# Filler matmuls on TensorE between staged waits for the last gather group of each odd tile

A Trainium2 kernel in raw Bass, reviewed for correctness before it was run.

## The reference

~~~python
import numpy as np
import jax
import jax.numpy as jnp
def _softmax(x, axis=-1):
    return jax.nn.softmax(x, axis=axis)
def _gelu(x):
    return jax.nn.gelu(x, approximate=True)
def _silu(x):
    return jax.nn.silu(x)
def _sigmoid(x):
    return jax.nn.sigmoid(x)
def _layernorm(x, axis=-1, eps=1e-05):
    m = jnp.mean(x, axis=axis, keepdims=True)
    v = jnp.var(x, axis=axis, keepdims=True)
    return (x - m) / jnp.sqrt(v + eps)
def _scatter_add(tgt, idx, src, axis=0):
    return tgt.at[idx].add(src)
def _segment_sum(src, seg, n):
    return jax.ops.segment_sum(src, seg, n)
kernel_name = 'mk_dlrm_tower_d1_rec_r8_9914cb'
def setup_inputs(seed: int=0):
    np.random.seed(seed)
    _w = jnp.asarray
    def _rec_inputs():
        import jax
        import jax.numpy as jnp
        _tk = jax.random.key(seed)
        ids = jnp.stack([jax.random.randint(jax.random.fold_in(_tk, 200 + f), (512,), 0, v, jnp.int32) for f, v in enumerate([1250, 12500, 1250, 1000, 1250, 1250, 125000, 12500, 1250, 1000, 1000, 1250, 1000, 12500, 12500, 12500, 12500, 1250, 12500, 12500, 1250, 1250, 1000, 1250, 1250, 1000])], axis=1)
        tbl_0 = 0.05 * jax.random.normal(jax.random.fold_in(_tk, 500 + 0), (1250, 128), jnp.float32)
        tbl_1 = 0.05 * jax.random.normal(jax.random.fold_in(_tk, 500 + 1), (12500, 128), jnp.float32)
        tbl_2 = 0.05 * jax.random.normal(jax.random.fold_in(_tk, 500 + 2), (1250, 128), jnp.float32)
        tbl_3 = 0.05 * jax.random.normal(jax.random.fold_in(_tk, 500 + 3), (1000, 128), jnp.float32)
        tbl_4 = 0.05 * jax.random.normal(jax.random.fold_in(_tk, 500 + 4), (1250, 128), jnp.float32)
        tbl_5 = 0.05 * jax.random.normal(jax.random.fold_in(_tk, 500 + 5), (1250, 128), jnp.float32)
        tbl_6 = 0.05 * jax.random.normal(jax.random.fold_in(_tk, 500 + 6), (125000, 128), jnp.float32)
        tbl_7 = 0.05 * jax.random.normal(jax.random.fold_in(_tk, 500 + 7), (12500, 128), jnp.float32)
        tbl_8 = 0.05 * jax.random.normal(jax.random.fold_in(_tk, 500 + 8), (1250, 128), jnp.float32)
        tbl_9 = 0.05 * jax.random.normal(jax.random.fold_in(_tk, 500 + 9), (1000, 128), jnp.float32)
        tbl_10 = 0.05 * jax.random.normal(jax.random.fold_in(_tk, 500 + 10), (1000, 128), jnp.float32)
        tbl_11 = 0.05 * jax.random.normal(jax.random.fold_in(_tk, 500 + 11), (1250, 128), jnp.float32)
        tbl_12 = 0.05 * jax.random.normal(jax.random.fold_in(_tk, 500 + 12), (1000, 128), jnp.float32)
        tbl_13 = 0.05 * jax.random.normal(jax.random.fold_in(_tk, 500 + 13), (12500, 128), jnp.float32)
        tbl_14 = 0.05 * jax.random.normal(jax.random.fold_in(_tk, 500 + 14), (12500, 128), jnp.float32)
        tbl_15 = 0.05 * jax.random.normal(jax.random.fold_in(_tk, 500 + 15), (12500, 128), jnp.float32)
        tbl_16 = 0.05 * jax.random.normal(jax.random.fold_in(_tk, 500 + 16), (12500, 128), jnp.float32)
        tbl_17 = 0.05 * jax.random.normal(jax.random.fold_in(_tk, 500 + 17), (1250, 128), jnp.float32)
        tbl_18 = 0.05 * jax.random.normal(jax.random.fold_in(_tk, 500 + 18), (12500, 128), jnp.float32)
        tbl_19 = 0.05 * jax.random.normal(jax.random.fold_in(_tk, 500 + 19), (12500, 128), jnp.float32)
        tbl_20 = 0.05 * jax.random.normal(jax.random.fold_in(_tk, 500 + 20), (1250, 128), jnp.float32)
        tbl_21 = 0.05 * jax.random.normal(jax.random.fold_in(_tk, 500 + 21), (1250, 128), jnp.float32)
        tbl_22 = 0.05 * jax.random.normal(jax.random.fold_in(_tk, 500 + 22), (1000, 128), jnp.float32)
        tbl_23 = 0.05 * jax.random.normal(jax.random.fold_in(_tk, 500 + 23), (1250, 128), jnp.float32)
        tbl_24 = 0.05 * jax.random.normal(jax.random.fold_in(_tk, 500 + 24), (1250, 128), jnp.float32)
        tbl_25 = 0.05 * jax.random.normal(jax.random.fold_in(_tk, 500 + 25), (1000, 128), jnp.float32)
        _rk = jax.random.fold_in(_tk, 7)
        r_dense_x = -0.000514642 + 1.00011 * jax.random.normal(jax.random.fold_in(_rk, 101), (512, 128), jnp.float32)
        W_top1 = 0.0456912 * jax.random.normal(jax.random.fold_in(_tk, 801), (479, 512), jnp.float32)
        W_top2 = 0.0441942 * jax.random.normal(jax.random.fold_in(_tk, 802), (512, 256), jnp.float32)
        W_top3 = 0.0625 * jax.random.normal(jax.random.fold_in(_tk, 803), (256, 1), jnp.float32)
        b_top1 = jnp.zeros((512,), jnp.float32)
        b_top2 = jnp.zeros((256,), jnp.float32)
        return (r_dense_x, ids, tbl_0, tbl_1, tbl_2, tbl_3, tbl_4, tbl_5, tbl_6, tbl_7, tbl_8, tbl_9, tbl_10, tbl_11, tbl_12, tbl_13, tbl_14, tbl_15, tbl_16, tbl_17, tbl_18, tbl_19, tbl_20, tbl_21, tbl_22, tbl_23, tbl_24, tbl_25, W_top1, b_top1, W_top2, b_top2, W_top3)
    r_dense_x, ids, tbl_0, tbl_1, tbl_2, tbl_3, tbl_4, tbl_5, tbl_6, tbl_7, tbl_8, tbl_9, tbl_10, tbl_11, tbl_12, tbl_13, tbl_14, tbl_15, tbl_16, tbl_17, tbl_18, tbl_19, tbl_20, tbl_21, tbl_22, tbl_23, tbl_24, tbl_25, W_top1, b_top1, W_top2, b_top2, W_top3 = _rec_inputs()
    def _L0_rec_setup():
        import jax, jax.numpy as jnp
        import numpy as np
        F = 26
        D = 128
        B = 2048
        _TRIU_I, _TRIU_J = np.triu_indices(F + 1, k=1)
        _TRIU_I = jnp.asarray(_TRIU_I)
        _TRIU_J = jnp.asarray(_TRIU_J)
        key = jax.random.key(seed)
        k1, k2 = jax.random.split(key)
        sparse_x = jax.random.normal(k1, (B, F, D), dtype=jnp.float32)
        dense_x = jax.random.normal(k2, (B, D), dtype=jnp.float32)
        return {'sparse_x': sparse_x, 'dense_x': dense_x}
    _L0_rec_all = _L0_rec_setup()
    _L0_rec_in = {k: v for k, v in _L0_rec_all.items() if k in ()}
    del _L0_rec_all
    return {'r_dense_x': r_dense_x, 'ids': ids, 'tbl_0': tbl_0, 'tbl_1': tbl_1, 'tbl_2': tbl_2, 'tbl_3': tbl_3, 'tbl_4': tbl_4, 'tbl_5': tbl_5, 'tbl_6': tbl_6, 'tbl_7': tbl_7, 'tbl_8': tbl_8, 'tbl_9': tbl_9, 'tbl_10': tbl_10, 'tbl_11': tbl_11, 'tbl_12': tbl_12, 'tbl_13': tbl_13, 'tbl_14': tbl_14, 'tbl_15': tbl_15, 'tbl_16': tbl_16, 'tbl_17': tbl_17, 'tbl_18': tbl_18, 'tbl_19': tbl_19, 'tbl_20': tbl_20, 'tbl_21': tbl_21, 'tbl_22': tbl_22, 'tbl_23': tbl_23, 'tbl_24': tbl_24, 'tbl_25': tbl_25, 'W_top1': W_top1, 'b_top1': b_top1, 'W_top2': W_top2, 'b_top2': b_top2, 'W_top3': W_top3}
def reference(r_dense_x, ids, tbl_0, tbl_1, tbl_2, tbl_3, tbl_4, tbl_5, tbl_6, tbl_7, tbl_8, tbl_9, tbl_10, tbl_11, tbl_12, tbl_13, tbl_14, tbl_15, tbl_16, tbl_17, tbl_18, tbl_19, tbl_20, tbl_21, tbl_22, tbl_23, tbl_24, tbl_25, W_top1, b_top1, W_top2, b_top2, W_top3):
    import jax
    import jax.numpy as jnp
    def _L0_rec_ref(sparse_x, dense_x):
        import jax, jax.numpy as jnp
        import numpy as np
        F = 26
        D = 128
        B = 2048
        _TRIU_I, _TRIU_J = np.triu_indices(F + 1, k=1)
        _TRIU_I = jnp.asarray(_TRIU_I)
        _TRIU_J = jnp.asarray(_TRIU_J)
        combined = jnp.concatenate([sparse_x, dense_x[:, None, :]], axis=1)
        interact = jnp.einsum('bfd,bgd->bfg', combined, combined)
        return interact[:, _TRIU_I, _TRIU_J]
    e = jnp.stack([tbl_0[ids[:, 0]], tbl_1[ids[:, 1]], tbl_2[ids[:, 2]], tbl_3[ids[:, 3]], tbl_4[ids[:, 4]], tbl_5[ids[:, 5]], tbl_6[ids[:, 6]], tbl_7[ids[:, 7]], tbl_8[ids[:, 8]], tbl_9[ids[:, 9]], tbl_10[ids[:, 10]], tbl_11[ids[:, 11]], tbl_12[ids[:, 12]], tbl_13[ids[:, 13]], tbl_14[ids[:, 14]], tbl_15[ids[:, 15]], tbl_16[ids[:, 16]], tbl_17[ids[:, 17]], tbl_18[ids[:, 18]], tbl_19[ids[:, 19]], tbl_20[ids[:, 20]], tbl_21[ids[:, 21]], tbl_22[ids[:, 22]], tbl_23[ids[:, 23]], tbl_24[ids[:, 24]], tbl_25[ids[:, 25]]], axis=1)
    z = _L0_rec_ref(e, r_dense_x)
    z = z.reshape(z.shape[0], -1)
    h = jnp.concatenate([z, r_dense_x], axis=1)
    h = jnp.maximum(h @ W_top1 + b_top1, 0.0)
    h = jnp.maximum(h @ W_top2 + b_top2, 0.0)
    y = h @ W_top3
    return y
_drawn_inputs = setup_inputs
def setup_inputs(seed=0):
    import zlib
    import numpy as np
    out = dict(_drawn_inputs(seed))
    spreads = {'b_top1': (0.0, 0.1), 'b_top2': (0.0, 0.1)}
    factors = {}
    for name, (base, spread) in spreads.items():
        noise = np.random.default_rng([zlib.crc32(name.encode()), seed]).standard_normal(out[name].shape)
        drawn = base * np.exp(spread * noise) if base else spread * noise
        out[name] = jnp.asarray(drawn.astype(out[name].dtype))
    for name, factor in factors.items():
        out[name] = (out[name] * factor).astype(out[name].dtype)
    return out
~~~

## The kernel before

This version passed the check below.

~~~python
from contextlib import ExitStack
import concourse.bass as bass
from concourse import mybir
F32 = mybir.dt.float32
F32R = mybir.dt.float32r
I32 = mybir.dt.int32
ALU = mybir.AluOpType
ACT = mybir.ActivationFunctionType
P = 128
TILES = 4
BATCH = TILES * P
FIELDS = 26
SLOTS = FIELDS + 1
D = 128
VOCAB = [1250, 12500, 1250, 1000, 1250, 1250, 125000, 12500, 1250, 1000, 1000, 1250, 1000,
         12500, 12500, 12500, 12500, 1250, 12500, 12500, 1250, 1250, 1000, 1250, 1250, 1000]
LOOK_FIELDS = [3, 9, 10, 12, 22, 25, 0, 2, 4, 5]
GATHER_FIELDS = [f for f in range(FIELDS) if f not in LOOK_FIELDS]
NL = len(LOOK_FIELDS)
NG = len(GATHER_FIELDS)
DENSE = NL
SLOT_FIELDS = LOOK_FIELDS + [FIELDS] + GATHER_FIELDS
CHUNKS = [-(-VOCAB[f] // P) for f in LOOK_FIELDS]
MAX_CHUNKS = max(CHUNKS)
CHUNK_KINDS = sorted(set(CHUNKS))
COUPLES = NL // 2
STEPS = [CHUNKS[2 * j] for j in range(COUPLES)]
STEP0 = [sum(STEPS[:j]) for j in range(COUPLES + 1)]
ACT_STEPS = [0, 1, 1, 1, 1]
DVE_STEPS = [STEPS[j] - ACT_STEPS[j] for j in range(COUPLES)]
DVE_STEP0 = [sum(DVE_STEPS[:j]) for j in range(COUPLES + 1)]
ACT_STEP0 = [sum(ACT_STEPS[:j]) for j in range(COUPLES + 1)]
RING = 8
WIDE_HELD = 2
HEAD = 4
assert all(CHUNKS[2 * j] == CHUNKS[2 * j + 1] for j in range(COUPLES))
assert STEPS[0] <= RING
ARENA = 68
PLACE = [0, 8, 16, 24, 32, 40, 48, 58, 0, 10]
FREED_BY = [None] * 8 + [0, 1]
for _i in range(8, NL):
    _last = max(f for f in range(8) if PLACE[f] < PLACE[_i] + CHUNKS[_i] and PLACE[_i] < PLACE[f] + CHUNKS[f])
    assert FREED_BY[_i] == _last // 2
HELD = 2
PASSES = TILES // HELD
GROUP = 4
NGROUPS = NG // GROUP
H1 = 512
H2 = 256
N1 = H1 // P
N2 = H2 // P
HALF = N1 // 2
JQ = P // 4
QB = JQ // 2
PACKS = [
    (16, 0, [(1, 0, 11), (0, 1, 16)]),
    (8, 0, [(1, 0, 8), (0, 1, 8)]),
    (4, 0, [(8, 8, 3), (1, 0, 4), (0, 1, 4)]),
    (24, 16, [(1, 0, 3), (0, 1, 8)]),
    (2, 0, [(4, 4, 6), (1, 0, 2), (0, 1, 2)]),
    (1, 0, [(2, 2, 13)]),
    (26, 24, [(0, 1, 2)]),
]
PACK_ENDS = [0, 2, 6]
DOTS = [(16, 11, 1), (4, 12, 3), (1, 3, len(PACKS))]
def pack_order():
    order = []
    for g0, f0, dims in PACKS:
        box = [(f0, g0)]
        for step_g, step_f, count in dims:
            box = [(f + n * step_f, g + n * step_g) for f, g in box for n in range(count)]
        order += box
    return order
PAIRS = SLOTS * (SLOTS - 1) // 2
assert sorted(pack_order()) == [(f, g) for f in range(SLOTS) for g in range(f + 1, SLOTS)]
PAIR_CHUNKS = -(-PAIRS // P)
def pack_count(dims):
    n = 1
    for _, _, count in dims:
        n *= count
    return n
for _c, _end in enumerate(PACK_ENDS):
    assert sum(pack_count(dims) for _, _, dims in PACKS[:_end + 1]) >= min(PAIRS, (_c + 1) * P)
def turn_index(t, g):
    return 1 + t * NGROUPS + g
def build(nc, ids_gather, ids_look, x, tables, looks, w1, b1, w2, b2, w3, out):
    with ExitStack() as ctx:
        def sb(name, shape, dt=F32):
            return ctx.enter_context(nc.sbuf_tensor(name, shape, dt))
        def sem(name):
            return ctx.enter_context(nc.semaphore(name))
        ident = sb("ident", [P, P])
        zeros = sb("zeros", [P, P])
        row_ids = sb("row_ids", [P, len(CHUNK_KINDS), MAX_CHUNKS])
        minus_ids = sb("minus_ids", [P, len(CHUNK_KINDS), MAX_CHUNKS])
        ids_rows = sb("ids_rows", [P, TILES * NG], I32)
        ids_wide = sb("ids_wide", [P, WIDE_HELD, 2 * BATCH], I32)
        with nc.sbuf_tensor("table", [P, ARENA, D], F32) as table:
            pass
        low = sb("low", [P, ARENA, D], F32R)
        high = sb("high", [P, ARENA, D], F32R)
        onehot = sb("onehot", [P, RING, 2 * BATCH], F32R)
        apart = sb("apart", [P, 2 * BATCH])
        rows = sb("rows", [P, HELD * NG, D])
        x_rows = sb("x_rows", [P, TILES, D])
        dense = sb("dense", [P, BATCH])
        vecs = sb("vecs", [P, HELD * P // 2, SLOTS, 2])
        known = sb("known", [P, (BATCH - HELD * P) // 2, NL + 1, 2])
        dots = sb("dots", [P, SLOTS, 32])
        pairs = sb("pairs", [P, PAIR_CHUNKS * P])
        pairs_t = sb("pairs_t", [P, PAIR_CHUNKS, P])
        w1_sb = sb("w1_sb", [P, PAIR_CHUNKS + 1, H1])
        w2_sb = sb("w2_sb", [P, N1, H2])
        w3_sb = sb("w3_sb", [P, N2])
        b1_sb = sb("b1_sb", [P, N1])
        b2_sb = sb("b2_sb", [P, N2])
        h1 = sb("h1", [P, N1, P])
        h2 = sb("h2", [P, N2, P])
        y = sb("y", [1, BATCH])
        turn_ps = ctx.enter_context(nc.psum_tensor("turn_ps", [P, 2, 512], F32))
        gram_ps = ctx.enter_context(nc.psum_tensor("gram_ps", [P, 2, 512], F32))
        look_ps = ctx.enter_context(nc.psum_tensor("look_ps", [P, 4, 512], F32))
        ids_landed = sem("ids_landed")
        wide_landed = [sem(f"wide_landed{j}") for j in range(COUPLES)]
        wide_first_landed = sem("wide_first_landed")
        table_first_landed = sem("table_first_landed")
        table_landed = [sem(f"table_landed{i}") for i in range(NL)]
        x_landed, w1_landed, w2_landed, small_landed = sem("x_landed"), sem("w1_landed"), sem("w2_landed"), sem("small_landed")
        rows_landed = [[sem(f"rows_landed{h}_{g}") for g in range(NGROUPS)] for h in range(HELD)]
        blank = sem("blank")
        consts_ready = sem("consts_ready")
        zeros_ready = sem("zeros_ready")
        high_ready = sem("high_ready")
        low_ready = sem("low_ready")
        hot_dve = sem("hot_dve")
        hot_act = sem("hot_act")
        hot_first = sem("hot_first")
        high_first = sem("high_first")
        low_first = sem("low_first")
        apart_ready = sem("apart_ready")
        minus_ready = sem("minus_ready")
        step_used = sem("step_used")
        look_saved = sem("look_saved")
        known_saved = sem("known_saved")
        last_look_saved = sem("last_look_saved")
        turned = sem("turned")
        turn_saved = sem("turn_saved")
        gram_done = sem("gram_done")
        dots_ready = sem("dots_ready")
        pairs_packed = sem("pairs_packed")
        pairs_turned = sem("pairs_turned")
        pairs_saved = [sem("pairs_saved_act"), sem("pairs_saved_dve")]
        h1_done = sem("h1_done")
        h1_saved = [sem("h1_saved_dve"), sem("h1_saved_act")]
        h2_done = sem("h2_done")
        h2_saved = [sem("h2_saved_dve"), sem("h2_saved_act")]
        y_done = sem("y_done")
        y_saved = sem("y_saved")
        out_landed = sem("out_landed")
        def part(arena, i):
            return arena[:, PLACE[i]:PLACE[i] + CHUNKS[i], :]
        def kind(j):
            return CHUNK_KINDS.index(STEPS[j])
        def h1_cols(n):
            return look_ps[:, 2 + n // HALF, (n % HALF) * P:(n % HALF + 1) * P]
        def turned_pairs(c):
            return look_ps[:, 1 - c % 2, (2 + c // 2) * P:(3 + c // 2) * P]
        def tile_vecs(t, slots):
            h = t % HELD
            return vecs[:, h * P // 2:(h + 1) * P // 2, slots, :]
        def head_part(arena):
            return arena[:, PLACE[0]:PLACE[0] + HEAD, :]
        def rest_part(arena):
            return arena[:, PLACE[0] + HEAD:PLACE[0] + CHUNKS[0], :]
        block = ctx.enter_context(nc.Block())
        @block.sync
        def _(sp):
            def wide_dma(j):
                if j >= WIDE_HELD:
                    sp.wait_ge(hot_dve, DVE_STEP0[j - WIDE_HELD + 1])
                    if ACT_STEP0[j - WIDE_HELD + 1] > 0:
                        sp.wait_ge(hot_act, ACT_STEP0[j - WIDE_HELD + 1])
                sp.dma_start(ids_wide[:, j % WIDE_HELD, :],
                             ids_look[j * 2 * BATCH:(j + 1) * 2 * BATCH].rearrange("(o n) -> o n", o=1)
                             .to_broadcast([P, 2 * BATCH])).then_inc(wide_landed[j], 16)
            def table_dma(i):
                if FREED_BY[i] is not None:
                    sp.wait_ge(step_used, STEP0[FREED_BY[i] + 1])
                sp.dma_start(part(table, i), looks[i].rearrange("(p k) d -> p k d", p=P)
                             ).then_inc(table_landed[i], 16)
            sp.dma_start(ids_rows[:], ids_gather).then_inc(ids_landed, 16)
            first_table = looks[0].rearrange("(p k) d -> p k d", p=P)
            first_ids = ids_look[0:2 * BATCH].rearrange("(f n) -> f n", f=2)
            sp.dma_start(ids_wide[:, 0, 0:BATCH], first_ids[0:1].to_broadcast([P, BATCH])
                         ).then_inc(wide_first_landed, 16)
            sp.dma_start(head_part(table), first_table[:, 0:HEAD]).then_inc(table_first_landed, 16)
            sp.dma_start(rest_part(table), first_table[:, HEAD:]).then_inc(table_landed[0], 16)
            sp.dma_start(ids_wide[:, 0, BATCH:], first_ids[1:2].to_broadcast([P, BATCH])
                         ).then_inc(wide_landed[0], 16)
            table_dma(1)
            wide_dma(1)
            table_dma(2)
            table_dma(3)
            sp.dma_start(x_rows[:], x.rearrange("(t p) d -> p t d", p=P)).then_inc(x_landed, 16)
            table_dma(4)
            table_dma(5)
            table_dma(6)
            wide_dma(2)
            table_dma(7)
            table_dma(8)
            wide_dma(3)
            table_dma(9)
            wide_dma(4)
            sp.dma_start(w1_sb[:].rearrange("p c n -> p (c n)"), w1).then_inc(w1_landed, 16)
            sp.dma_start(b1_sb[:], b1).then_inc(small_landed, 16)
            sp.dma_start(b2_sb[:], b2).then_inc(small_landed, 16)
            sp.dma_start(w3_sb[:], w3).then_inc(small_landed, 16)
            sp.dma_start(w2_sb[:], w2.rearrange("(n p) m -> p n m", p=P)).then_inc(w2_landed, 16)
            sp.wait_ge(y_saved, TILES + 1)
            sp.dma_start(out.rearrange("b o -> o b"), y[:]).then_inc(out_landed, 16)
            sp.wait_ge(out_landed, 16)
        @block.gpsimd
        def _(pool):
            for n, chunks in enumerate(CHUNK_KINDS):
                nc.gpsimd.iota(row_ids[:, n, 0:chunks], pattern=[[1, chunks]], base=0, channel_multiplier=chunks,
                               allow_small_or_imprecise_dtypes=True).then_inc(consts_ready, 1)
            nc.gpsimd.memset(ident[:], 0.0).then_inc(blank, 1)
            pool.wait_ge(blank, 1)
            nc.gpsimd.affine_select(out=ident[:], in_=ident[:], compare_op=ALU.not_equal, fill=1.0, base=0,
                                    pattern=[[-1, P]], channel_multiplier=1).then_inc(consts_ready, 1)
            pool.wait_ge(ids_landed, 16)
            for t in range(TILES):
                h = t % HELD
                for i in range(NG):
                    if t >= HELD and i % GROUP == 0:
                        pool.wait_ge(turned, turn_index(t - HELD, i // GROUP) + 1)
                    nc.gpsimd.indirect_dma_start(
                        rows[:, h * NG + i, :], None, tables[GATHER_FIELDS[i]],
                        bass.IndirectOffsetOnAxis(ap=ids_rows[:, t * NG + i:t * NG + i + 1], axis=0)
                    ).then_inc(rows_landed[h][i // GROUP], 16)
        @block.tensor
        def _(pe):
            def first_look_up(f):
                head = HEAD if f == 0 else 1
                order = [(name, k) for name in ("high", "low") for k in range(head)]
                order += [(name, k) for k in range(head, STEPS[0]) for name in ("high", "low")]
                for name, k in order:
                    if name == "high":
                        pe.wait_ge(hot_first if f == 0 else hot_dve, k + 1)
                    if f == 0 and k == 0:
                        pe.wait_ge(high_first if name == "high" else low_first, 1)
                    if k == head or f == 1 and k == 0:
                        pe.wait_ge(high_ready if name == "high" else low_ready, f + 1)
                    weights = part(high if name == "high" else low, f)[:, k, :]
                    mm = nc.tensor.matmul(look_ps[:, f, :], weights, onehot[:, k, f * BATCH:(f + 1) * BATCH],
                                          start=(name == "high" and k == 0),
                                          stop=(name == "low" and k == STEPS[0] - 1))
                    if f == 1 and name == "low":
                        mm.then_inc(step_used, 1)
            def look_up(j):
                if j >= 2:
                    pe.wait_ge(look_saved, j - 1)
                for k in range(STEPS[j]):
                    if k < DVE_STEPS[j]:
                        pe.wait_ge(hot_dve, DVE_STEP0[j] + k + 1)
                    else:
                        pe.wait_ge(hot_act, ACT_STEP0[j] + k - DVE_STEPS[j] + 1)
                    for f in range(2):
                        for name in ("high", "low"):
                            i = 2 * j + f
                            if k == 0:
                                pe.wait_ge(high_ready if name == "high" else low_ready, i + 1)
                            weights = part(high if name == "high" else low, i)[:, k, :]
                            mm = nc.tensor.matmul(look_ps[:, j % 2 * 2 + f, :], weights,
                                                  onehot[:, (STEP0[j] + k) % RING, f * BATCH:(f + 1) * BATCH],
                                                  start=(name == "high" and k == 0),
                                                  stop=(name == "low" and k == STEPS[j] - 1))
                    mm.then_inc(step_used, 1)
                    if j == COUPLES - 1 and k % 2 == 1 and k < 2 * NGROUPS:
                        pe.wait_ge(turn_saved, turn_index(0, k // 2) - 1)
                        pe.wait_ge(rows_landed[0][k // 2], 16 * GROUP)
                        turn(turn_index(0, k // 2), 0, k // 2)
            def turn_x():
                pe.wait_ge(x_landed, 16)
                for i in range(TILES):
                    mm = nc.tensor.transpose(turn_ps[:, 0, i * P:(i + 1) * P], x_rows[:, i, :], ident[:])
                mm.then_inc(turned, 1)
            def turn(n, h, g):
                for i in range(GROUP):
                    mm = nc.tensor.transpose(turn_ps[:, n % 2, i * P:(i + 1) * P],
                                             rows[:, h * NG + g * GROUP + i, :], ident[:])
                mm.then_inc(turned, 1)
            def turn_second(r, g):
                pe.wait_ge(turn_saved, r * (HELD * NGROUPS) + turn_index(1, g) - 1)
                pe.wait_ge(rows_landed[1][g], r * (16 * GROUP) + 16 * GROUP)
                turn(turn_index(1, g), 1, g)
            def turn_next(g):
                pe.wait_ge(turn_saved, turn_index(2, g) - 1)
                pe.wait_ge(rows_landed[0][g], PASSES * (16 * GROUP))
                turn(turn_index(2, g), 0, g)
            def gram(h):
                for b in range(2):
                    for q in range(QB):
                        for j in range(4):
                            s = h * P + j * JQ + b * QB + q
                            v = vecs[:, s // 2, :, s % 2]
                            mm = nc.tensor.matmul(gram_ps[32 * j:32 * j + SLOTS, b, q * SLOTS:(q + 1) * SLOTS],
                                                  v, v, start=True, stop=True)
                mm.then_inc(gram_done, 1)
            def layer1_dense(r, h):
                for n in range(N1):
                    nc.tensor.matmul(h1_cols(n), w1_sb[:, PAIR_CHUNKS, n * P:(n + 1) * P],
                                     dense[:, bass.ds(r * (HELD * P) + h * P, P)],
                                     start=(n % HALF == 0), stop=False, skip_group_check=True)
            def turn_pairs(r, h, c):
                pe.wait_ge(pairs_packed, r * (HELD * PAIR_CHUNKS) + h * PAIR_CHUNKS + c + 1)
                if c == 0:
                    pe.wait_ge(last_look_saved, 2)
                if c == 1:
                    pe.wait_ge(known_saved, 1)
                    pe.wait_ge(y_saved, r * HELD + h + 1)
                if c == 2:
                    pe.wait_ge(pairs_saved[0], r * (HELD * 2) + h * 2 + 1)
                nc.tensor.transpose(turned_pairs(c), pairs[:, c * P:(c + 1) * P], ident[:]).then_inc(pairs_turned, 1)
            def layer1_pairs(r, h, c):
                if c < 2:
                    pe.wait_ge(pairs_saved[0], r * (HELD * 2) + h * 2 + c + 1)
                else:
                    pe.wait_ge(pairs_saved[1], r * HELD + h + 1)
                for n in range(N1):
                    mm = nc.tensor.matmul(h1_cols(n), w1_sb[:, c, n * P:(n + 1) * P],
                                          pairs_t[:, c, :], start=False, stop=(c == PAIR_CHUNKS - 1),
                                          skip_group_check=True)
                    if c == PAIR_CHUNKS - 1 and n % HALF == HALF - 1:
                        mm.then_inc(h1_done, 1)
            def layer1(r, h):
                turn_pairs(r, h, 0)
                turn_pairs(r, h, 1)
                layer1_pairs(r, h, 0)
                turn_pairs(r, h, 2)
                layer1_pairs(r, h, 1)
                layer1_pairs(r, h, 2)
            def layer2(r, h, m):
                for n in range(N1):
                    if m == 0:
                        pe.wait_ge(h1_saved[n // HALF], r * (HELD * HALF) + h * HALF + n % HALF + 1)
                    mm = nc.tensor.matmul(look_ps[:, m, 0:P], w2_sb[:, n, m * P:(m + 1) * P],
                                          h1[:, n, :], start=(n == 0), stop=(n == N1 - 1))
                mm.then_inc(h2_done, 1)
            def layer3(r, h):
                for m in range(N2):
                    pe.wait_ge(h2_saved[m], r * HELD + h + 1)
                    mm = nc.tensor.matmul(look_ps[0:1, 0, P:2 * P], w3_sb[:, m:m + 1], h2[:, m, :],
                                          start=(m == 0), stop=(m == N2 - 1))
                mm.then_inc(y_done, 1)
            pe.wait_ge(zeros_ready, 1)
            for b in range(2):
                for q in range(0, QB, 4):
                    nc.tensor.matmul(gram_ps[:, b, q * SLOTS:(q + 4) * SLOTS], zeros[:], zeros[:, 0:4 * SLOTS],
                                     start=True, stop=True)
            first_look_up(0)
            first_look_up(1)
            pe.wait_ge(consts_ready, len(CHUNK_KINDS) + 1)
            turn_x()
            for j in range(1, COUPLES):
                look_up(j)
            pe.wait_ge(last_look_saved, 1)
            pe.wait_ge(w1_landed, 16)
            pe.wait_ge(w2_landed, 16)
            with pe.Fori(0, PASSES) as r:
                pe.wait_ge(look_saved, r + COUPLES)
                pe.wait_ge(turn_saved, r * (HELD * NGROUPS) + turn_index(1, 0))
                gram(0)
                layer1_dense(r, 0)
                layer1(r, 0)
                turn_second(r, 0)
                layer2(r, 0, 0)
                turn_second(r, 1)
                layer2(r, 0, 1)
                turn_second(r, 2)
                turn_second(r, 3)
                layer3(r, 0)
                pe.wait_ge(look_saved, r * 2 + COUPLES)
                pe.wait_ge(turn_saved, r * (HELD * NGROUPS) + turn_index(2, 0))
                gram(1)
                layer1_dense(r, 1)
                layer1(r, 1)
                layer2(r, 1, 0)
                layer2(r, 1, 1)
                layer3(r, 1)
                for g in range(NGROUPS):
                    turn_next(g)
        @block.vector
        def _(dve):
            copy = nc.vector.tensor_copy
            def subtract(out, a, b):
                return nc.vector.tensor_tensor(out, a, b.bitcast(F32), ALU.subtract)
            def make_low(i):
                dve.wait_ge(high_ready, i + 1)
                subtract(part(low, i), part(table, i), part(high, i)).then_inc(low_ready, 1)
            def make_first_hot(f, k0, k1):
                for k in range(k0, k1):
                    cols = slice(f * BATCH, (f + 1) * BATCH)
                    nc.vector.tensor_scalar(onehot[:, k, cols], ids_wide[:, 0, cols], row_ids[:, kind(0), k:k + 1],
                                            None, ALU.is_equal).then_inc(hot_first if f == 0 else hot_dve, 1)
            def make_hot(j, k):
                if k == 0:
                    dve.wait_ge(wide_landed[j], 16)
                q = STEP0[j] + k
                dve.wait_ge(step_used, q - RING + 1)
                nc.vector.tensor_scalar(onehot[:, q % RING, :], ids_wide[:, j % WIDE_HELD, :],
                                        row_ids[:, kind(j), k:k + 1], None, ALU.is_equal).then_inc(hot_dve, 1)
            def pack(t):
                dve.wait_ge(gram_done, t + 1)
                done = at = 0
                for piece, (first, count, until) in enumerate(DOTS):
                    products = gram_ps[:, :, 0:QB * SLOTS].rearrange("p h (q g) -> p g h q", g=SLOTS)
                    nc.vector.transpose(dots[:, first:first + count, :], products[:, first:first + count]
                                        ).then_inc(dots_ready, 1)
                    dve.wait_ge(dots_ready, t * len(DOTS) + piece + 1)
                    for m in range(done, until):
                        g, f, dims = PACKS[m]
                        n = pack_count(dims)
                        src = bass.AP(tensor=dots[:].tensor, offset=g * 32 + f,
                                      ap=[[SLOTS * 32, P]] + [[32 * step_g + step_f, count]
                                                              for step_g, step_f, count in dims])
                        names = "abc"[:len(dims)]
                        dst = pairs[:, at:at + n]
                        if len(dims) > 1:
                            dst = dst.rearrange(f"p ({' '.join(names)}) -> p {' '.join(names)}",
                                                **{a: d[2] for a, d in zip(names, dims)})
                        ins = copy(dst, src)
                        if m in PACK_ENDS:
                            ins.then_inc(pairs_packed, 1)
                        at += n
                    done = until
            def save_pairs(t):
                dve.wait_ge(pairs_turned, (t + 1) * PAIR_CHUNKS)
                copy(pairs_t[:, 2, :], turned_pairs(2)).then_inc(pairs_saved[1], 1)
            def save_h1(t):
                dve.wait_ge(h1_done, t * 2 + 1)
                for n in range(HALF):
                    nc.vector.tensor_scalar(h1[:, n, :], h1_cols(n), b1_sb[:, n:n + 1],
                                            0.0, ALU.add, ALU.max).then_inc(h1_saved[0], 1)
            def save_h2(t):
                dve.wait_ge(h2_done, t * 2 + 1)
                nc.vector.tensor_scalar(h2[:, 0, :], look_ps[:, 0, 0:P], b2_sb[:, 0:1], 0.0, ALU.add,
                                        ALU.max).then_inc(h2_saved[0], 1)
            nc.vector.memset(zeros[:], 0.0).then_inc(zeros_ready, 1)
            nc.vector.memset(pairs[:, PAIRS:], 0.0)
            dve.wait_ge(consts_ready, len(CHUNK_KINDS))
            for n, chunks in enumerate(CHUNK_KINDS):
                nc.vector.tensor_scalar(minus_ids[:, n, 0:chunks], row_ids[:, n, 0:chunks], -1.0, None, ALU.mult
                                        ).then_inc(minus_ready, 1)
            dve.wait_ge(wide_first_landed, 16)
            make_first_hot(0, 0, HEAD)
            dve.wait_ge(high_first, 1)
            subtract(head_part(low), head_part(table), head_part(high)).then_inc(low_first, 1)
            make_first_hot(0, HEAD, STEPS[0])
            dve.wait_ge(high_ready, 1)
            subtract(rest_part(low), rest_part(table), rest_part(high)).then_inc(low_ready, 1)
            dve.wait_ge(wide_landed[0], 16)
            make_first_hot(1, 0, HEAD)
            make_low(1)
            make_first_hot(1, HEAD, STEPS[0])
            for j in range(1, COUPLES):
                make_low(2 * j)
                make_hot(j, 0)
                make_low(2 * j + 1)
                for k in range(1, DVE_STEPS[j]):
                    make_hot(j, k)
            dve.wait_ge(step_used, STEP0[COUPLES])
            results = look_ps[:, (COUPLES - 1) % 2 * 2 + 1, :].rearrange("p (b o) -> p b o", o=2)
            copy(vecs[:, :, NL - 1, :], results[:, 0:HELD * P // 2]).then_inc(last_look_saved, 1)
            copy(known[:, :, NL - 1, :], results[:, HELD * P // 2:]).then_inc(last_look_saved, 1)
            dve.wait_ge(small_landed, 48)
            for t in range(TILES):
                pack(t)
                save_pairs(t)
                save_h1(t)
                save_h2(t)
        @block.scalar
        def _(act):
            copy = nc.scalar.copy
            def make_high(i):
                act.wait_ge(table_landed[i], 16)
                copy(part(high, i), part(table, i)).then_inc(high_ready, 1)
            def make_hot(j):
                k = DVE_STEPS[j]
                q = STEP0[j] + k
                m = ACT_STEP0[j]
                act.wait_ge(wide_landed[j], 16)
                act.wait_ge(step_used, q - RING + 1)
                if m > 0:
                    act.wait_ge(hot_act, m)
                nc.scalar.activation(apart[:], ids_wide[:, j % WIDE_HELD, :], ACT.Abs,
                                     bias=minus_ids[:, kind(j), k:k + 1]).then_inc(apart_ready, 1)
                act.wait_ge(apart_ready, m + 1)
                nc.scalar.activation(onehot[:, q % RING, :], apart[:], ACT.Relu, bias=1.0, scale=-1.0
                                     ).then_inc(hot_act, 1)
            def save_look(j):
                act.wait_ge(step_used, STEP0[j + 1])
                fields = 2 if j < COUPLES - 1 else 1
                b = j % 2 * 2
                results = look_ps[:, b:b + fields, :].rearrange("p f (b o) -> p b f o", o=2)
                slots = slice(2 * j, 2 * j + fields)
                mine = copy(vecs[:, :, slots, :], results[:, 0:HELD * P // 2])
                if j == COUPLES - 1:
                    mine.then_inc(look_saved, 1)
                later = copy(known[:, :, slots, :], results[:, HELD * P // 2:])
                if j < COUPLES - 1:
                    later.then_inc(look_saved, 1)
                else:
                    later.then_inc(known_saved, 1)
            def save_x():
                act.wait_ge(turned, 1)
                copy(dense[:], turn_ps[:, 0, :])
                turned_x = turn_ps[:, 0, :].rearrange("p (b o) -> p b o", o=2)
                copy(vecs[:, :, DENSE, :], turned_x[:, 0:HELD * P // 2])
                copy(known[:, :, DENSE, :], turned_x[:, HELD * P // 2:]).then_inc(turn_saved, 1)
            def place_known(t):
                act.wait_ge(gram_done, t - HELD + 1)
                act.wait_ge(known_saved, 1)
                act.wait_ge(last_look_saved, 2)
                at = (t - HELD) * P // 2
                copy(tile_vecs(t, slice(0, NL + 1)), known[:, at:at + P // 2]).then_inc(look_saved, 1)
            def save_turn(t, g):
                n = turn_index(t, g)
                s = NL + 1 + g * GROUP
                act.wait_ge(turned, n + 1)
                copy(tile_vecs(t, slice(s, s + GROUP)),
                     turn_ps[:, n % 2, :].rearrange("p (s b o) -> p b s o", s=GROUP, o=2)).then_inc(turn_saved, 1)
            def save_pairs(t):
                for c in range(2):
                    act.wait_ge(pairs_turned, t * PAIR_CHUNKS + c + 1)
                    copy(pairs_t[:, c, :], turned_pairs(c)).then_inc(pairs_saved[0], 1)
            def save_h1(t):
                act.wait_ge(h1_done, t * 2 + 2)
                for n in range(HALF, N1):
                    nc.scalar.activation(h1[:, n, :], h1_cols(n), ACT.Relu,
                                         bias=b1_sb[:, n:n + 1]).then_inc(h1_saved[1], 1)
            def save_h2(t):
                act.wait_ge(h2_done, t * 2 + 2)
                nc.scalar.activation(h2[:, 1, :], look_ps[:, 1, 0:P], ACT.Relu,
                                     bias=b2_sb[:, 1:2]).then_inc(h2_saved[1], 1)
            def save_y(t):
                act.wait_ge(y_done, t + 1)
                copy(y[:, t * P:(t + 1) * P], look_ps[0:1, 0, P:2 * P]).then_inc(y_saved, 1)
            act.wait_ge(zeros_ready, 1)
            nc.scalar.activation(y[:, 0:P], zeros[0:1, :], ACT.Relu).then_inc(y_saved, 1)
            act.wait_ge(minus_ready, len(CHUNK_KINDS))
            act.wait_ge(table_first_landed, 16)
            copy(head_part(high), head_part(table)).then_inc(high_first, 1)
            act.wait_ge(table_landed[0], 16)
            copy(rest_part(high), rest_part(table)).then_inc(high_ready, 1)
            make_high(1)
            make_high(2)
            make_high(3)
            save_look(0)
            make_hot(1)
            make_high(4)
            make_high(5)
            save_x()
            save_look(1)
            make_hot(2)
            make_high(6)
            make_high(7)
            save_look(2)
            make_hot(3)
            make_high(8)
            make_high(9)
            save_look(3)
            make_hot(4)
            save_turn(0, 0)
            save_turn(0, 1)
            save_turn(0, 2)
            save_turn(0, 3)
            save_look(4)
            act.wait_ge(small_landed, 48)
            save_pairs(0)
            save_h1(0)
            save_turn(1, 0)
            save_turn(1, 1)
            save_h2(0)
            save_turn(1, 2)
            save_turn(1, 3)
            save_y(0)
            place_known(2)
            save_pairs(1)
            save_h1(1)
            save_h2(1)
            save_y(1)
            for g in range(NGROUPS):
                save_turn(2, g)
            place_known(3)
            save_pairs(2)
            save_h1(2)
            save_turn(3, 0)
            save_turn(3, 1)
            save_h2(2)
            save_turn(3, 2)
            save_turn(3, 3)
            save_y(2)
            save_pairs(3)
            save_h1(3)
            save_h2(3)
            save_y(3)
def kernel(**inputs):
    import numpy as np
    import concourse.bacc as bacc
    from concourse.bass_utils import run_bass_kernel_spmd
    row_of = {}
    for i in range(SLOTS):
        for j in range(i + 1, SLOTS):
            row_of[i, j] = len(row_of)
    order = [row_of[tuple(sorted((SLOT_FIELDS[f], SLOT_FIELDS[g])))] for f, g in pack_order()]
    w1_in = np.asarray(inputs["W_top1"])
    w1 = np.zeros(((PAIR_CHUNKS + 1) * P, H1), w1_in.dtype)
    w1[:PAIRS] = w1_in[np.array(order)]
    w1[PAIR_CHUNKS * P:] = w1_in[PAIRS:]
    ids = np.asarray(inputs["ids"])
    arrays = {
        "ids_gather": ids[:, GATHER_FIELDS].reshape(TILES, P, NG).transpose(1, 0, 2).reshape(P, -1),
        "ids_look": ids[:, LOOK_FIELDS].T.reshape(-1),
        "x": inputs["r_dense_x"],
        "w1": w1.reshape(PAIR_CHUNKS + 1, P, H1).transpose(1, 0, 2).reshape(P, -1),
        "b1": np.asarray(inputs["b_top1"]).reshape(N1, P).T,
        "w2": inputs["W_top2"],
        "b2": np.asarray(inputs["b_top2"]).reshape(N2, P).T,
        "w3": np.asarray(inputs["W_top3"]).reshape(N2, P).T,
    }
    for i, f in enumerate(LOOK_FIELDS):
        rows = np.asarray(inputs[f"tbl_{f}"])
        padded = np.zeros((CHUNKS[i] * P, D), rows.dtype)
        padded[:VOCAB[f]] = rows
        arrays[f"tbl_{f}"] = padded
    for f in GATHER_FIELDS:
        arrays[f"tbl_{f}"] = inputs[f"tbl_{f}"]
    nc = bacc.Bacc("TRN2", target_bir_lowering=False, num_devices=1)
    given, dram = {}, {}
    for name, a in arrays.items():
        given[f"{name}_dram"] = np.ascontiguousarray(a)
        dram[name] = nc.dram_tensor(f"{name}_dram", given[f"{name}_dram"].shape,
                                    mybir.dt.from_np(given[f"{name}_dram"].dtype), kind="ExternalInput").ap()
    out = nc.dram_tensor("out_dram", (BATCH, 1), F32, kind="ExternalOutput").ap()
    build(nc, dram["ids_gather"], dram["ids_look"], dram["x"], {f: dram[f"tbl_{f}"] for f in GATHER_FIELDS},
          [dram[f"tbl_{f}"] for f in LOOK_FIELDS], dram["w1"], dram["b1"], dram["w2"], dram["b2"], dram["w3"], out)
    result = run_bass_kernel_spmd(nc, [given], core_ids=[0])
    return result.results[0]["out_dram"]
~~~

## The change

While TensorE waits for the last four gathered fields of the second held tile, it would sit idle and its clock could fall back to half rate. The change splits that wait into one step per gather. After each of the first three steps it issues `FILLERS` zero matmuls into a PSUM bank that is free at that point. The array stays busy, so the transposes and the second tile's tower should run at the full clock, and no result changes.

~~~diff
--- before.py
+++ after.py
@@ -41,8 +41,9 @@
 for _i in range(8, NL):
     _last = max(f for f in range(8) if PLACE[f] < PLACE[_i] + CHUNKS[_i] and PLACE[_i] < PLACE[f] + CHUNKS[f])
     assert FREED_BY[_i] == _last // 2
 HELD = 2
+FILLERS = 4
 PASSES = TILES // HELD
 GROUP = 4
 NGROUPS = NG // GROUP
 H1 = 512
@@ -289,10 +290,18 @@
                 for i in range(GROUP):
                     mm = nc.tensor.transpose(turn_ps[:, n % 2, i * P:(i + 1) * P],
                                              rows[:, h * NG + g * GROUP + i, :], ident[:])
                 mm.then_inc(turned, 1)
+            def keep_clock():
+                for _ in range(FILLERS):
+                    nc.tensor.matmul(gram_ps[:, 0, 0:4 * SLOTS], zeros[:], zeros[:, 0:4 * SLOTS],
+                                     start=True, stop=True)
             def turn_second(r, g):
                 pe.wait_ge(turn_saved, r * (HELD * NGROUPS) + turn_index(1, g) - 1)
+                if g == NGROUPS - 1:
+                    for i in range(1, GROUP):
+                        pe.wait_ge(rows_landed[1][g], r * (16 * GROUP) + 16 * i)
+                        keep_clock()
                 pe.wait_ge(rows_landed[1][g], r * (16 * GROUP) + 16 * GROUP)
                 turn(turn_index(1, g), 1, g)
             def turn_next(g):
                 pe.wait_ge(turn_saved, turn_index(2, g) - 1)
~~~

## The check

The check is the build for the chip, then a run in the instruction-level simulator with its race detector on. The run must end, and the outputs must be finite and agree with the reference within bounds. The ways it can end:

A. it passes
B. a data race: two accesses to the same memory (SBUF, PSUM or DRAM) that nothing orders, a PSUM bank conflict among them
C. a semaphore race: a wait that different increments can meet, or an increment or clear that is not ordered with a wait and can change what the wait sees
D. deadlock or hang: instructions wait on each other for ever, whether the build finds the cycle, the simulator stops, or the run times out
E. NaN or inf turns up in an output or on the way
F. wrong values: finite, but they differ from the reference by more than the check allows
G. a read of memory that was never written or still holds another tile's data, or an access out of bounds
H. the build refuses the kernel: no space, an operand or instruction that the hardware rules do not allow, or a check of the builder such as low-precision accumulation
I. the chip stops the program with an error

## The review, before the run

**PSUM bank written by the fillers.** `keep_clock` writes `gram_ps[:, 0, 0:4 * SLOTS]`, which is 108 columns of bank 0 on all 128 partitions. The only other engine on `gram_ps` is VectorE, through the three transposes in `pack(t)`. The fillers run in `turn_second(r, 3)`, after `layer2(r, 0, 0)`. That call waits `h1_saved[0]` up to `4r + 2`, the second increment of `save_h1(2r)`. VectorE reaches it only after `pack(2r)`, where each transpose is followed by `dve.wait_ge(dots_ready, ...)`. The reads are therefore over before the fillers start.

The next reader, `pack(2r + 1)`, waits `gram_done` at `2r + 2`. `gram(1)` raises that later on the same in-order engine. There is no data race or bank collision here.

**Contents of that bank.** `gram(1)` rewrites rows 0–26 of each quadrant for all 16 × 27 columns with `start=True`. Rows 27–31 were zero from the opening fill and are written zero again. No accumulation group is open in bank 0, so clearing its written-bits harms nothing. `h1_cols` and the layer outputs are in `look_ps`, and the transposes of `turn_x` and `turn` go to `turn_ps`.

**Operands.** `zeros` is memset once, and TensorE waited `zeros_ready` before the first matmul. The shape and dtype equal those of the opening zero fill, which built before. The data is finite and fully written.

**Counts and progress.** `rows_landed[1][3]` receives four gathers × 16 for tile 1 and four × 16 for tile 3.
- At r = 0 the waits are 16, 32, 48, 64. At r = 1 they are 80, 96, 112, 128. All are reachable.
- Tile 3's gathers wait for `turned` at `turn_index(1, 3) + 1`, which `turn(…, 1, 3)` raises after the wait for 64. The two trips cannot mix.
- The gathers that a trip's fillers wait for do not depend on that trip's fillers, so no cycle appears.

**The semaphore itself.** This deserves the least trust:

`pe.wait_ge(rows_landed[1][g], r * (16 * GROUP) + 16 * i)`

Four indirect DMAs share this one semaphore. The Pool block issues them back to back with `.then_inc(rows_landed[h][i // GROUP], 16)`, and no wait on one's completion precedes the next. All four can be in flight together.

The Trainium skill's page "DMA: Bandwidth & Descriptors" says that each of the 16 engines posts its own +1. It also says that completions are not ordered between DMAs, and that a partial count over two DMAs in flight does not name which has landed. It asks for one semaphore per in-flight slot.

So 16 can be met by the first gather, by another, or by, say, four engine increments from each. The same holds for 32 and 48. The old code waited only for 64 or 128, the sum of everything issued so far, which only one set of increments can meet. The rest of the kernel keeps to this too: `small_landed` is awaited only at its full 48, and the `table_landed` and `wide_landed` transfers have a semaphore each.

The author's likely defence is that nothing is read on the strength of the partial waits. The fillers read only `zeros`, and the full wait still stands before `turn`. That protects the values, and the output should be right. It does not make the waits determinate. A detector that checks semaphores as well as memory should object to the first wait for 16 at r = 0.

The remaining way to pass is a detector that treats DMAs of one Pool queue as completing in order, or that looks only at memory accesses. No line of the kernel supplies that order.

**Numerics and build.** There is no new arithmetic in the outputs, no new allocation, and the register expressions have the form already used in the loop.

A 0.22, B 0.03, C 0.70, D 0.01, E 0.005, F 0.01, G 0.005, H 0.015, I 0.005

Forecast: C.

## The result

The version failed with a semaphore race.

~~~text
SemaphoreRace: PE (I-833) waits for semaphore $129 rows_landed1_3 >= 16, which can be met by Pool (I-182) (incremented it to 16) and also by Pool (I-191) (incremented it to 64): on hardware the wait may pass after either.
~~~

## The repair

A later version passed the same check. Against the failing version:

~~~diff
--- before.py
+++ after.py
@@ -128,6 +128,7 @@
         table_landed = [sem(f"table_landed{i}") for i in range(NL)]
         x_landed, w1_landed, w2_landed, small_landed = sem("x_landed"), sem("w1_landed"), sem("w2_landed"), sem("small_landed")
         rows_landed = [[sem(f"rows_landed{h}_{g}") for g in range(NGROUPS)] for h in range(HELD)]
+        gather_begun = sem("gather_begun")
         blank = sem("blank")
         consts_ready = sem("consts_ready")
         zeros_ready = sem("zeros_ready")
@@ -239,6 +240,8 @@
                         rows[:, h * NG + i, :], None, tables[GATHER_FIELDS[i]],
                         bass.IndirectOffsetOnAxis(ap=ids_rows[:, t * NG + i:t * NG + i + 1], axis=0)
                     ).then_inc(rows_landed[h][i // GROUP], 16)
+                    if h == HELD - 1 and i // GROUP == NGROUPS - 1:
+                        pool.sem_inc(gather_begun, 1)
         @block.tensor
         def _(pe):
             def first_look_up(f):
@@ -299,7 +302,7 @@
                 pe.wait_ge(turn_saved, r * (HELD * NGROUPS) + turn_index(1, g) - 1)
                 if g == NGROUPS - 1:
                     for i in range(1, GROUP):
-                        pe.wait_ge(rows_landed[1][g], r * (16 * GROUP) + 16 * i)
+                        pe.wait_ge(gather_begun, r * GROUP + i)
                         keep_clock()
                 pe.wait_ge(rows_landed[1][g], r * (16 * GROUP) + 16 * GROUP)
                 turn(turn_index(1, g), 1, g)
~~~

## Which parts matter

Each of these was run through the same check:

- only the part of the repair at lines 131 to 131 (from `blank = sem("blank")`) of the failing version: failed with a semaphore race, as before
- the repair without its part at lines 242 to 242 (from `@block.tensor`) of the failing version: deadlocked ("DeadlockException: Deadlock detected! / simulate(): machine quiescent with 51 timeline(s) still parked — deadlock: /   core 0 I-1218: parked on SemWait { wait: SyncWait { sync_type: semaphore, id: 149, ant_name: Some("gram_done"), wait_mode: sem_ge_imm, wait_value: Some(2), wait_reg: None }, receive_overhead_ns: 7 }")
- the repair without its part at lines 302 to 302 (from `pe.wait_ge(rows_landed[1][g], r * (16 * GROUP) + 16 * i)`) of the failing version: failed with a semaphore race, as before

## Why

**The fault.** The change adds three waits on partial counts of one semaphore in `turn_second`:

`pe.wait_ge(rows_landed[1][g], r * (16 * GROUP) + 16 * i)`

They run for `g == NGROUPS - 1`, which is group 3, with `i` from 1 to 3. At `r = 0` the thresholds are 16, 32 and 48, and at `r = 1` they are 80, 96 and 112. The printed threshold of 16 needs `r = 0` and `i = 1`, so the message names the first added wait on the first trip.

**Who raises the semaphore.** The Pool block issues four gathers for this group in each odd tile, each with `.then_inc(rows_landed[h][i // GROUP], 16)`. Inside the group no wait stands between one gather and the next: the wait on `turned` comes only at `i % GROUP == 0` and only for `t >= HELD`. All four can be in flight together, and nothing orders their completions.

In the simulated run I-182 took the count to 16 and I-191 took it to 64, which is the fourth of the four increments. Since nothing orders the two DMAs, either could be the one that first brings the count to 16. That is what the tool reports: the wait "can be met by" both.

The older wait for 64 (128 at `r = 1`) was never in doubt. It asks for the sum of every increment that can have been issued by then. Tile 3's gathers of this group wait on `turned`, which TensorE raises only after the wait for 64.

**The repair.** It has three parts.
- The declaration of `gather_begun`.
- `pool.sem_inc(gather_begun, 1)` after each gather of group 3 in the odd tiles. That gives four increments per pass.
- The partial waits moved to `pe.wait_ge(gather_begun, r * GROUP + i)`: 1, 2, 3 and then 5, 6, 7.

All increments of `gather_begun` are +1 from the Pool's own instruction stream, in program order. Exactly one increment therefore makes each count. This cures the race. The full wait on `rows_landed` before `turn` is kept, and it still carries the data dependence.

The meaning of the step has changed, though. `gather_begun` says that Pool has got past issuing a gather, not that its rows have landed.

**What the runs of parts decide.**
- The declaration alone leaves the race, as it must.
- Declaration and increments without the moved wait also leave the race. The new semaphore does not help while the partial waits stay on `rows_landed`.
- Declaration and moved wait without the increments deadlocks. TensorE reaches the wait for `gather_begun` at 1 in `turn_second(r, 3)`, and nothing raises it. `gram(1)` comes later in TensorE's order, so `gram_done` stays at 1.

In that deadlock the printed waiter wants `gram_done` at 2. That fits VectorE in `pack(1)`. ScalarE's `place_known(3)` asks for the same count, but it lies after `save_turn(1, 3)`, which needs the transposes TensorE has not reached.

The moved wait removes the race and the increments make that wait satisfiable. The declaration is there for both. Leaving only the declaration out was not run.

**Not settled.** No run shows whether the fillers keep the clock up, with either pacing. A semaphore per gather, awaited at its full count, would keep the pacing by landing (not run).

## On a chip

The wait really is indeterminate on a chip: the page "DMA: Bandwidth & Descriptors" says an intermediate count over DMAs in flight does not tell which bytes have landed. By the code it should not corrupt results, because the fillers read only `zeros`, write a `gram_ps` bank already drained by `pack`, and the full wait still precedes `turn`. What would vary is when the fillers start; no run on a chip is shown.

## The review in hindsight

The review was right, down to the instance: it expected an objection to "the first wait for 16 at r = 0", and the tool named exactly that threshold. The deciding step was to ask which increments can make a partial count: "All four can be in flight together." It then set the old wait for the full sum against the new partial ones.

It also kept apart two questions that are easily merged. It closed the memory side, the `gram_ps` bank through `dots_ready` and `h1_saved`, and then declined to let that clear the semaphore: "That protects the values". The remaining 0.22 for a pass rested on a detector that would take DMAs of one Pool queue as ordered, or look only at memory accesses, and the result excludes both.

## What to carry to other kernels

When a change adds a wait on a semaphore that several DMAs raise, ask whether the threshold is the sum of every increment that can have been issued by then. While several of the DMAs can be in flight together, a smaller count does not name one of them, even if all come from one queue, and here the check refused it although no data is read on its strength. For mere pacing, use increments that one engine makes in program order and keep the full wait for the data. Add the increments and the waits together: here the moved wait without its increments deadlocked.
